# A change to a kernel

A Trainium2 kernel in raw Bass. Each change is traced through the code before it is run; then its result is given, and at the end why.

## The inputs

From the reference program:

~~~python
kernel_name = 'mk_hybrid_d2_jaxref_r8_68a1e7'
~~~

The reference program's inputs, by name, type and shape:

~~~text
L0_attn_a_x: float32 [2, 512, 256]
L0_attn_a_Wq: float32 [256, 2048]
L0_attn_a_Wk: float32 [256, 2048]
L0_attn_a_Wv: float32 [256, 2048]
L0_attn_a_Wo: float32 [2048, 256]
L0_attn_a_betas: float32 [1, 16, 1, 128]
L0_attn_b_Wq: float32 [256, 2048]
L0_attn_b_bq: float32 [2048]
L0_attn_b_Wk: float32 [256, 2048]
L0_attn_b_bk: float32 [2048]
L0_attn_b_Wv: float32 [256, 2048]
L0_attn_b_bv: float32 [2048]
L0_attn_b_Wo: float32 [2048, 256]
L0_attn_b_bo: float32 [256]
L0_ffn_gate_w: float32 [8, 256]
L0_ffn_shared_gate_w: float32 [1, 256]
L0_ffn_shared_gate_up_w: float32 [1408, 256]
L0_ffn_shared_down_w: float32 [256, 704]
L0_ffn_w13: float32 [8, 352, 256]
L0_ffn_w2: float32 [8, 256, 176]
L1_attn_a_Wq: float32 [256, 256]
L1_attn_a_bq: float32 [256]
L1_attn_a_Wk: float32 [64, 256]
L1_attn_a_bk: float32 [64]
L1_attn_a_Wv: float32 [64, 256]
L1_attn_a_bv: float32 [64]
L1_attn_a_Wo: float32 [256, 256]
L1_attn_a_bo: float32 [256]
L1_attn_b_Wq: float32 [256, 256]
L1_attn_b_Wk: float32 [256, 64]
L1_attn_b_Wv: float32 [256, 64]
L1_attn_b_Wout: float32 [256, 256]
L1_ffn_gate_w: float32 [8, 256]
L1_ffn_w1: float32 [8, 256, 352]
L1_ffn_w2: float32 [8, 176, 256]
L1_ffn_sw1: float32 [176, 256]
L1_ffn_sw2: float32 [176, 256]
L1_ffn_sw3: float32 [256, 176]
~~~

## The kernel

This version passes the check below. Parts that the changes do not touch are left out, as marked.

~~~python
from contextlib import ExitStack
import concourse.bass as bass
from concourse import mybir
ALU = mybir.AluOpType
ACT = mybir.ActivationFunctionType
AX = mybir.AxisListType
F32 = mybir.dt.float32
F32R = mybir.dt.float32r
BF16 = mybir.dt.bfloat16
U32 = mybir.dt.uint32
I32 = mybir.dt.int32
P = 128
B, S, D = 2, 512, 256
TOK = B * S
NT = TOK // P
TB = S // P
DC = D // P
HALF = 512
# ... lines 19 to 21 left out
N_EXP, TOP_K, INTER = 8, 2, 176
# ... lines 23 to 27 left out
SH_COLS = SH_DOWN + D
EXP_DOWN = 2 * DC * INTER
EXP_COLS = EXP_DOWN + 2 * D
ROWS = TOP_K * NT
XG_RING, Y_RING = 12, 8
E_PART = EXP_COLS // 2
# ... lines 34 to 40 left out
def f32(ap):
    return ap.bitcast(F32)
def spread(ap, n):
    return ap.unsqueeze(len(ap.shape)).broadcast_to([*ap.shape, n])
# ... lines 45 to 48 left out
        self.engine, self.sem, self.n = engine, sem, 0
# ... lines 50 to 53 left out
def product(pe, out, stationary, moving, first, last):
    (sh, sl), (mh, ml) = stationary, moving
    pe.matmul(out, sh, mh, start=first, stop=False, skip_group_check=True)
    pe.matmul(out, sh, ml, start=False, stop=False, skip_group_check=True)
    return pe.matmul(out, sl, mh, start=False, stop=last, skip_group_check=True)
# ... lines 59 to 77 left out
        self.res = res
# ... lines 79 to 96 left out
        at = slice(half * TB, (half + 1) * TB)
# ... lines 98 to 105 left out
class Norm:
    def __init__(self, nc, ctx, sem, name, res, banks, xn=None, by_segment=False, measured="",
                 by_run=False):
        sb = lambda what, shape: ctx.enter_context(nc.sbuf_tensor(f"{name}_{what}", shape, F32))
        self.res, self.banks, self.by_segment, self.measured, self.by_run = res, banks, by_segment, measured, by_run
        self.xn = sb("xn", [P, NT, D]) if xn is None else xn
# ... lines 112 to 124 left out
        x, res = self.res.x, self.res
# ... lines 126 to 144 left out
    def turn(self, pe, k, j, tile, c):
        rows = self.xn[:, tile, c * P:(c + 1) * P]
        if self.by_run:
            to = self.banks[k].rearrange("p (m g n) -> p g m n", g=GROUPS, n=RUN)[:, j, :, :]
            return pe.matmul(to, rows, self.res.by_token[:].rearrange("p (m n) -> p m n", n=RUN), start=True, stop=True,
                             skip_group_check=True)
# ... lines 151 to 179 left out
def ffn_stage(nc, name, res, shared, experts, gate_w, routing, scratch, owner_is_gated, renormalise, measured, out, held_hi=None):
# ... lines 181 to 184 left out
    with ExitStack() as ctx:
        sem = ctx.enter_context(Semaphores(nc, name))
        sb = lambda what, shape, dt=F32: ctx.enter_context(nc.sbuf_tensor(f"{name}_{what}", shape, dt))
        def first_of(what, shape):
            with nc.sbuf_tensor(f"{name}_{what}", shape, F32) as first:
                return first
        banks = [ctx.enter_context(nc.psum_tensor(f"{name}_bank{i}", [P, HALF], F32)) for i in range(8)]
# ... lines 192 to 194 left out
        norm = Norm(nc, ctx, sem, f"{name}_ln", res, [b[:] for b in banks[4:8]], measured=measured)
# ... lines 196 to 198 left out
        w_hi, w_lo = sb("w_hi", [P, held, SH_COLS], F32R), sb("w_lo", [P, held, SH_COLS], F32R)
# ... lines 200 to 208 left out
        earlier, ones, slot_iota = (sb(what, [P, P], BF16) for what in ("earlier", "ones", "slot_iota"))
# ... lines 210 to 221 left out
        probs, row_sum = sb("probs", [P, NT, N_EXP]), sb("row_sum", [P, NT])
# ... lines 223 to 228 left out
        before = sb("before", [P, 2, N_EXP, N_EXP])
        base, upto = sb("base", [P, N_EXP]), sb("upto", [P, N_EXP])
        slot, mine = sb("slot", [P, NT, N_EXP]), sb("mine", [P, TOP_K, NT, N_EXP])
# ... lines 232 to 283 left out
        def _(sp):
# ... lines 285 to 298 left out
            rows = y_rows[0:ROWS * P, :].rearrange("(k t p) d -> p k t d", k=TOP_K, p=P)
# ... lines 300 to 534 left out
        def _(act):
# ... lines 536 to 596 left out
            def x_out(i):
# ... lines 598 to 600 left out
                act.activation(xe_hi[:, i % 2, :], xt_bank[i % 2][:, 0:D], ACT.Copy).then_inc(xe_hi_done, 1)
# ... lines 602 to 606 left out
            def h_out(i):
# ... lines 608 to 610 left out
                act.activation(he_hi[0:IHALF, i % 2, :], ht_bank[i % 2][0:IHALF, 0:D], ACT.Copy).then_inc(he_hi_done, 1)
            def y_out(i):
# ... lines 613 to 615 left out
                act.activation(y[:, i % Y_RING, :], y_bank[i % 2][:, 0:D], ACT.Copy).then_inc(y_done, 1)
# ... lines 617 to 636 left out
        def _(dve):
            then = Chain(dve, step)
            def low(n):
                hi, lo = halves(n)
                dve.wait_ge(raw_hi_done, n + 1)
                dve.tensor_tensor(lo, raw[:, n % 3, :], f32(hi), ALU.subtract).then_inc(raw_lo_done, 1)
            def h_of(n, half):
# ... lines 644 to 650 left out
                dve.tensor_tensor(h_of_chunk(n)[k, half, :], up_rows[k, :], silu_of_chunk(n)[k, half, :], ALU.mult).then_inc(h_done, 1)
            def h_low(n, half):
# ... lines 653 to 656 left out
                dve.tensor_tensor(h_lo[k, n % 2, at], h_of_chunk(n)[k, half, :], f32(h_hi[k, n % 2, at]),
                                  ALU.subtract).then_inc(h_lo_done, 1)
# ... lines 659 to 661 left out
            dve.tensor_tensor(gate_lo[:], gate_raw[:], f32(gate_hi[:]), ALU.subtract).then_inc(gate_split, 1)
# ... lines 663 to 682 left out
            dve.tensor_tensor(shifted[:], logits[:, :, 0:N_EXP], top8[:, :, 0:1].broadcast_to([P, NT, N_EXP]),
                              ALU.subtract).then_inc(shifted_done, 1)
# ... lines 685 to 701 left out
            dve.tensor_tensor(tile_hit[:, :, 2, :], tile_iota.unsqueeze(1).broadcast_to([P, ROWS, TILES]),
                              spread(in_tile[:], TILES), ALU.is_equal).then_inc(tile_hit_done, 1)
# ... lines 704 to 713 left out
            dve.scalar_tensor_tensor(spare[:], found[:, 2, :], 1.0, spare_row, ALU.subtract, ALU.mult).then_inc(spare_done, 1)
# ... lines 715 to 758 left out
            def add_tiles(n):
# ... lines 760 to 762 left out
                for k in range(by_vector):
                    for t in (2 * n, 2 * n + 1):
                        if k:
                            dve.wait_ge(y_added, 2 * by_vector * n + 2 * (k - 1) + t % 2 + 1)
                        dve.scalar_tensor_tensor(res.x[:, t, :], yg[:, k, t, :], token_w[:, t, k:k + 1], res.x[:, t, :],
                                                 ALU.mult, ALU.add).then_inc(y_added, 1)
# ... lines 769 to 780 left out
            def choose():
                for k in range(TOP_K):
                    last = dve.tensor_tensor(mine[:, k, :, :], hit[:, k, :, :], probs[:], ALU.mult)
                then(last)
                then(dve.tensor_reduce(chosen[:].rearrange("p t k -> p k t"), mine[:], AX.X, ALU.add))
            def weigh():
                if renormalise:
# ... lines 788 to 790 left out
                    then(dve.tensor_tensor(token_w[:], chosen[:], spread(row_sum[:], TOP_K), ALU.mult))
                else:
                    then(dve.tensor_copy(token_w[:], chosen[:]))
            def diagonal(half):
                some = slice(half * TB, (half + 1) * TB)
                dve.tensor_tensor(weight_diagonal[:, some, :], res.ident[:].unsqueeze(1).broadcast_to([P, TB, P]), spread(token_w[:, some, 1], P),
                                  ALU.mult).then_inc(diagonal_done, 1)
# ... lines 798 to 805 left out
            def h_of_tile(i):
# ... lines 807 to 809 left out
                dve.tensor_tensor(h_e[:, i % 2, :], u_bank[i % 2][:, INTER:2 * INTER], silu_e[:, i % 2, :],
                                  ALU.mult).then_inc(h_e_done, 1)
            def low_x(i):
                dve.wait_ge(xe_hi_done, i + 1)
                dve.tensor_tensor(xe_lo[:, i % 2, :], xt_bank[i % 2][:, 0:D], f32(xe_hi[:, i % 2, :]), ALU.subtract).then_inc(xe_lo_done, 1)
            def low_h(i):
                dve.wait_ge(he_hi_done, i + 1)
                dve.tensor_tensor(he_lo[0:IHALF, i % 2, :], ht_bank[i % 2][0:IHALF, 0:D], f32(he_hi[0:IHALF, i % 2, :]),
                                  ALU.subtract).then_inc(he_lo_done, 1)
# ... lines 819 to 870 left out
HEADS, DH = 16, 128
GROUP = 4
GROUPS = HEADS // GROUP
WIDE = GROUP * DH
UNIT_OF_ROW = (0, 0, 1, 2)
UNIT_ROWS = ((0, 1), (2,), (3,))
ROW_AT = (0, P, 0, 0)
def wide_stage(nc, name, res, t, by_run):
    scale = 1.0 / DH ** 0.5
    with ExitStack() as ctx:
        sem = ctx.enter_context(Semaphores(nc, name))
        sb = lambda what, shape, dt=F32: ctx.enter_context(nc.sbuf_tensor(f"{name}_{what}", shape, dt))
        banks = [ctx.enter_context(nc.psum_tensor(f"{name}_bank{i}", [P, HALF], F32)) for i in range(8)]
        acc, s_bank, t_bank, o_bank, fill_bank = banks[:2], banks[2:4], banks[4:6], banks[6], banks[7]
# ... lines 885 to 905 stand in the diff
        w_loaded = [sem(f"w_loaded{p}") for p in "kvo"]
        w_hi_done = sem("w_hi_done")
        w_split = [sem(f"w_split{p}") for p in "kvo"]
        bias_loaded, bk_loaded, bv_loaded, bq_scaled = sem("bias_loaded"), sem("bk_loaded"), sem("bv_loaded"), sem("bq_scaled")
        k_ready, v_ready, q_ready = sem("k_ready"), sem("v_ready"), sem("q_ready")
        k_done, v_done, q_done = sem("k_done"), sem("v_done"), sem("q_done")
        scores_ready, max_done, exp_done, inverse_done, probs_done = (
            sem("scores_ready"), sem("max_done"), sem("exp_done"), sem("inverse_done"), sem("probs_done"))
# ... lines 914 to 919 stand in the diff
        group_w = (t["wb_k"], t["wb_v"], t["wb_o"])
        Q_FILLS = 8
        K_FILLS, V_FILLS = [("k", f) for f in range(4)], [("v", f) for f in range(4)]
        Q_ALL = [("q", f) for f in range(Q_FILLS)]
        FILLS_OF = (Q_ALL + K_FILLS + V_FILLS, K_FILLS + V_FILLS)
        FIRST_FILLS = K_FILLS + Q_ALL
        first_values = (fill_bank, o_bank, *t_bank)
        def score_bank(h, r):
            return s_bank[(3 * h + UNIT_OF_ROW[r]) % 2][:, ROW_AT[r]:ROW_AT[r] + (r + 1) * P]
        def turned_bank(h, u):
            return t_bank[(3 * h + u) % 2]
# ... lines 931 to 936 left out
        def fills_of_step(i, b, h, more):
# ... lines 938 to 941 left out
            mine = [(i + b, 1 - b, kind, f) for kind, f in fills[n * h:n * (h + 1)]]
            return [[one] for one in mine] if n == 4 else [[mine[0]], [], [mine[1]], []]
        sem.clear_past()
        block = ctx.enter_context(nc.Block())
        @block.sync
        def _(sp):
# ... lines 948 to 962 stand in the diff
                sp.dma_start(bq[:], t["bb_q"]).then_inc(bias_loaded, 16)
            load(0, load_queries)
            sp.dma_start(bo[:], t["bb_o"].partition_broadcast(P)).then_inc(bias_loaded, 16)
# ... lines 966 to 984 left out
        def _(pool):
            norm.gpsimd(pool)
            def split(i, some):
                for p in some:
# ... lines 989 to 1004 stand in the diff
            pool.wait_ge(bias_loaded, 32)
            if by_run:
# ... lines 1007 to 1023 stand in the diff
            keep_busy(pe, res, acc[0][:], 7)
            norm.tensor(pe)
            keep_busy(pe, res, acc[0][:], 7)
            pe.wait_ge(norm.lo_done, norm.ready(1 if by_run else 0))
            def weights(p, c, at, n):
                w = slice(c * WIDE + at, c * WIDE + at + n)
                return w_hi[:, p, w], w_lo[:, p, w]
            def fill(i, b, kind, f, bank):
                both = lambda c, at: (res.xh[:, c, at], res.xl[:, c, at])
                if kind == "k":
                    if f == 0:
                        pe.wait_ge(w_split[0], i + 1)
                    for c in range(DC):
                        last = product(pe, bank[:], weights(0, c, f * DH, DH), both(c, slice(b * S, (b + 1) * S)),
                                       c == 0, c == DC - 1)
                    last.then_inc(k_ready, 1)
                if kind == "q":
                    for j in range(2):
                        sub = slice((2 * f + j) * DH, (2 * f + j + 1) * DH)
                        for c in range(DC):
                            both_batches = tuple(x[:, c, :].rearrange("p (b n) -> p b n", b=B)[:, :, bass.ds(i * P, P)]
                                                 for x in (res.xh, res.xl))
                            last = product(pe, bank[:, j * B * P:(j + 1) * B * P], (wq_hi[:, c, sub], wq_lo[:, c, sub]),
                                           both_batches, j == 0 and c == 0, c == DC - 1)
                    last.then_inc(q_ready, 1)
                if kind == "v":
                    if f == 0:
                        pe.wait_ge(w_split[1], i + 1)
                    for c in range(DC):
                        last = product(pe, bank[:], both(c, slice(b * S + f * P, b * S + (f + 1) * P)),
                                       weights(1, c, 0, WIDE), c == 0, c == DC - 1)
                    last.then_inc(v_ready, 1)
            def next_fills(fills):
# ... lines 1057 to 1065 stand in the diff
                        read, n = v_done, 4 * U
                    pe.wait_ge(read, n)
                    fill(i, b, kind, f, fill_bank)
            def scores(b, h, n, u):
                if u == 2:
# ... lines 1071 to 1078 stand in the diff
            def turn(h, n, u):
                if u == 2:
                    pe.wait_ge(probs_t_done, 3 * n + 1)
                for r in UNIT_ROWS[u]:
# ... lines 1083 to 1089 stand in the diff
                for j in range(TB):
                    last = pe.matmul(o_bank[:, j * P:S], v[:, b, j, h * DH:(h + 1) * DH], probs_t[:, j, j * P:S],
                                     start=j == 0, stop=j == TB - 1, skip_group_check=True)
                last.then_inc(o_ready, 1)
            def project_out(h, n):
                pe.wait_ge(o_lo_done, n + 1)
                for j in range(TB):
                    at = slice(j * P, (j + 1) * P)
                    last = product(pe, acc[j // 2][:, j % 2 * D:(j % 2 + 1) * D], (o_hi[:, at], o_lo[:, at]),
                                   (w_hi[:, 2, h * D:(h + 1) * D], w_lo[:, 2, h * D:(h + 1) * D]), h == 0 and j % 2 == 0,
                                   h == GROUP - 1)
                last.then_inc(out_done, 1)
            def unit(i, b, more):
                U = B * i + b
                for h in range(GROUP):
                    n = GROUP * U + h
                    head_after = (b, h + 1, n + 1) if h + 1 < GROUP else (1 - b, 0, n + 1)
                    follows = more or h + 1 < GROUP
                    fills = fills_of_step(i, b, h, more)
                    if h and not more:
                        keep_busy(pe, res, fill_bank[:], 4)
# ... lines 1111 to 1117 stand in the diff
                    else:
                        keep_busy(pe, res, fill_bank[:], 8)
                    turn(h, n, 2)
                    if follows:
# ... lines 1122 to 1124 left out
                    if h == 0:
                        pe.wait_ge(v_done, TB * U + TB)
# ... lines 1127 to 1133 left out
                    if h == 0:
                        pe.wait_ge(acc_read, signals(2 * U))
                        pe.wait_ge(w_split[2], i + 1)
                    if not follows:
                        keep_busy(pe, res, fill_bank[:], 4)
# ... lines 1139 to 1145 stand in the diff
                if kind == "q" and f in (0, Q_FILLS // 2):
                    pe.wait_ge(wq_split, 1 if f == 0 else 2)
                if g >= 4:
                    pe.wait_ge(evacuated[FIRST_FILLS[g - 4][0]], FIRST_FILLS[g - 4][1] + 1)
                fill(0, 0, kind, f, ring[g % 4])
            for f in (0, 1):
                fill(0, 0, "v", f, first_values[f])
            pe.wait_ge(q_done, Q_FILLS)
# ... lines 1154 to 1158 left out
            pe.wait_ge(v_done, TB)
            keep_busy(pe, res, o_bank[:], 5)
            units(pe, unit)
            keep_busy(pe, res, fill_bank[:], 9)
        @block.scalar
# ... lines 1164 to 1170 stand in the diff
            act.activation(w_hi[:, 0, :], w_raw[:, 0, :], ACT.Copy).then_inc(k_hi_done, 1)
            norm.high_part(act, 2)
            norm.high_part(act, 3)
# ... lines 1174 to 1184 stand in the diff
                act.wait_ge(turned, 3 * n + u + 1)
                for r in UNIT_ROWS[u]:
                    from_ = turned_bank(h, u)[:, ROW_AT[r]:ROW_AT[r] + (r + 1) * P].rearrange("p (j q) -> p j q", q=P)
                    last = act.activation(probs_t[:, 0:r + 1, r * P:(r + 1) * P], from_, ACT.Copy)
                last.then_inc(probs_t_done, 1)
            def unit(i, b, more):
                U = B * i + b
                for h in range(GROUP):
# ... lines 1193 to 1195 left out
                    def next_fills(fills):
                        for i1, b1, kind, f in fills:
                            if kind == "k":
# ... lines 1199 to 1204 stand in the diff
                        exponentials(*after, 0)
                    turned_back(h, n, 2)
                    if follows:
# ... lines 1208 to 1210 left out
                    act.activation(o_hi[:], o_bank[:], ACT.Copy).then_inc(o_hi_done, 1)
# ... lines 1212 to 1214 left out
                    next_fills(fills[2] + fills[3])
            act.wait_ge(bk_loaded, 16)
            for f in range(GROUP):
# ... lines 1218 to 1223 stand in the diff
                exponentials(0, 0, u)
            units(act, unit)
        @block.vector
        def _(dve):
# ... lines 1228 to 1231 left out
            norm.low_part(dve, 0)
            norm.low_part(dve, 1)
            dve.wait_ge(k_hi_done, 1)
# ... lines 1235 to 1244 stand in the diff
            def evacuated(i, b, kind, f, bank):
# ... lines 1246 to 1257 stand in the diff
                    dve.wait_ge(v_ready, TB * (B * i + b) + f + 1)
                    dve.tensor_tensor(v[:, b, f, :], bank[:], bv[:], ALU.add).then_inc(v_done, 1)
            def row_max(h, n, u):
                dve.wait_ge(scores_ready, 3 * n + u + 1)
                for r in UNIT_ROWS[u]:
                    dve.tensor_reduce(neg_max[:, 4 * h + r:4 * h + r + 1], score_bank(h, r), AX.X, ALU.max,
                                      negate=True).then_inc(max_done, 1)
            def normalise(h, n, u):
                for r in UNIT_ROWS[u]:
                    one = row_sum[:, 4 * h + r:4 * h + r + 1]
# ... lines 1268 to 1274 stand in the diff
                for t in range(half * TB, (half + 1) * TB):
# ... lines 1276 to 1281 stand in the diff
                    dve.tensor_tensor(two, acc[a][:].rearrange("p (t d) -> p t d", d=D), two, ALU.add).then_inc(acc_read, 1)
            def unit(i, b, more):
                U = B * i + b
                for h in range(GROUP):
# ... lines 1286 to 1288 left out
                    def next_fills(fills):
                        for one in fills:
                            evacuated(*one, fill_bank)
# ... lines 1292 to 1298 left out
                    dve.tensor_tensor(o_lo[:], o_bank[:], f32(o_hi[:]), ALU.subtract).then_inc(o_lo_done, 1)
# ... lines 1300 to 1302 left out
                        normalise(*after, 2)
                    next_fills(fills[2] + fills[3])
                    if not more and h == 1:
# ... lines 1306 to 1312 stand in the diff
                row_max(0, 0, u)
            for f in (2, 3):
                evacuated(0, 0, "v", f, first_values[f])
            for u in (0, 1):
# ... lines 1317 to 1323 stand in the diff
PER_KV = Q_HEADS // KV_HEADS
SLOT = P // KV_HEADS
GQ_COLS = DC * P + D
GK_COLS = 2 * DC * P
WHOLE = 2 * P
def causal_gqa_stage(nc, name, res, t, held_hi):
    RING = 4
    with ExitStack() as ctx:
        sem = ctx.enter_context(Semaphores(nc, name))
        sb = lambda what, shape, dt=F32: ctx.enter_context(nc.sbuf_tensor(f"{name}_{what}", shape, dt))
        pairs = [ctx.enter_context(nc.psum_tensor(f"{name}_pair{i}", [P, 2, HALF], F32)) for i in range(RING)]
        norm = Norm(nc, ctx, sem, f"{name}_ln", res, [pairs[k // 2][:, k % 2, :] for k in range(NHALF * DC)], measured="first")
# ... lines 1336 to 1338 left out
        w_raw = sb("w_raw", [P, PER_KV, GQ_COLS])
        w_hi, w_lo = sb("w_hi", [P, PER_KV, GQ_COLS], F32R), sb("w_lo", [P, PER_KV, GQ_COLS], F32R)
        turn_q, turn_k = sb("turn_q", [P, S]), sb("turn_k", [P, S])
        columns, bv = sb("columns", [P, PER_KV + 4]), sb("bv", [P, P])
        bq, bk = columns[:, 0:PER_KV], columns[:, PER_KV:PER_KV + 1]
        low_rows, high_rows, shift_rows = (columns[:, PER_KV + 1 + n:PER_KV + 2 + n] for n in range(3))
        ident, pick = sb("ident_r", [P, P], F32R), sb("pick", [P, P], F32R)
        k = sb("k", [P, TOK])
        k_hi, k_lo, k_shift = (sb(what, [P, TOK], F32R) for what in ("k_hi", "k_lo", "k_shift"))
        v = sb("v", [P, NT, P])
        q, q_hi = sb("q", [P, S]), sb("q_hi", [P, S], F32R)
# ... lines 1350 to 1357 left out
        kv_hi_done, kv_split, wq_hi_done, wq_split, wo_hi_done, wo_split = (
            sem("kv_hi_done"), sem("kv_split"), sem("wq_hi_done"), sem("wq_split"), sem("wo_hi_done"), sem("wo_split"))
        shift_cleared, picks_made = sem("shift_cleared"), sem("picks_made")
        k_ready, k_rotated, k_hi_done, k_lo_done, k_shift_done = (
            sem("k_ready"), sem("k_rotated"), sem("k_hi_done"), sem("k_lo_done"), sem("k_shift_done"))
        v_ready, v_done = sem("v_ready"), sem("v_done")
        q_ready, q_rotated, q_hi_done, q_split = sem("q_ready"), sem("q_rotated"), sem("q_hi_done"), sem("q_split")
# ... lines 1365 to 1380 left out
        def ring_order():
            both = lambda kind, U, n, some=(0, 1): [(kind, U, n, h) for h in some]
            order = [("norm", 0), ("norm", 1), ("keys", 0), ("q", 0), ("values", 0)]
# ... lines 1384 to 1405 left out
        ring = ring_order()
        place = {step: n for n, step in enumerate(ring)}
# ... lines 1408 to 1415 left out
        def read(step):
# ... lines 1417 to 1419 left out
            if kind == "keys":
                return k_rotated, B
            if kind == "values":
                return v_done, at[0] + 1
# ... lines 1424 to 1433 left out
        def _(sp):
            sp.dma_start(kv_raw[:], t["wc_kv"]).then_inc(kv_loaded, 16)
            whole = t["wc_q"].rearrange("c p n -> p c n")
            sp.dma_start(w_raw[:, :, wq], whole[:, :, wq]).then_inc(wq_loaded, 16)
# ... lines 1438 to 1440 left out
            sp.dma_start(w_raw[:, :, wo], whole[:, :, wo]).then_inc(wo_loaded, 16)
            for one in range(N_EXP):
                sp.dma_start(f32(held_hi[:, one, :]), t["experts1_parts"][0][one]).then_inc(held_loaded, 16)
            sp.wait_ge(held_loaded, 16 * N_EXP)
        @block.gpsimd
        def _(pool):
            norm.gpsimd(pool)
            pool.wait_ge(norm.normed, NT)
            pool.wait_ge(wq_hi_done, 1)
            for c in range(PER_KV):
                pool.tensor_tensor(w_lo[:, c, wq], w_raw[:, c, wq], f32(w_hi[:, c, wq]), ALU.subtract).then_inc(wq_split, 1)
            pool.memset(f32(shift[:]), 0.0).then_inc(shift_cleared, 1)
            pool.wait_ge(wo_hi_done, 1)
            pool.tensor_tensor(w_lo[:, :, wo], w_raw[:, :, wo], f32(w_hi[:, :, wo]), ALU.subtract).then_inc(wo_split, 1)
            following.root(pool, 0)
        @block.tensor
        def _(pe):
# ... lines 1458 to 1460 left out
            def take(*step):
                if place[step] >= RING:
                    pe.wait_ge(*read(ring[place[step] - RING]))
                return held(*step)
            def keys(b):
# ... lines 1466 to 1480 left out
            def project_q(U):
                b, c = divmod(U, PER_KV)
                pe.wait_ge(wq_split, c + 1)
# ... lines 1484 to 1487 left out
                last.then_inc(q_ready, 1)
            def natural(U, r):
                to = [take("natural", U, r, h) for h in range(2)]
                b = U // PER_KV
                if r == 3:
                    pe.wait_ge(q_split, U + 1)
                    pe.wait_ge(k_lo_done, b + 1)
# ... lines 1495 to 1499 left out
                for g in range(KV_HEADS):
                    last = pe.matmul(to[g // 2][:, g % 2, r * P:n], res.ident_bf[:], res.causal[:], start=False, stop=True,
                                     skip_group_check=True)
                    if g % 2:
                        last.then_inc(nat_ready, 1)
            def shift_queries(U):
# ... lines 1506 to 1511 left out
                for r in range(TB):
                    last = pe.matmul(to[:, r * P:(r + 1) * P], shift[:, r, :], ident[:], start=False, stop=True,
                                     skip_group_check=True)
                last.then_inc(shift_ready, 1)
            def scores_of(U, j, g, part, to):
# ... lines 1517 to 1519 left out
                pe.matmul(to[:, g % 2, 0:n], k_part[slot(g), at], q_part[slot(g), :], start=part == 0, stop=False,
                          skip_group_check=True)
# ... lines 1522 to 1527 left out
            def step(U, x):
# ... lines 1529 to 1533 left out
                if x == 0:
                    pe.wait_ge(q_split, V + 1)
                    pe.wait_ge(k_lo_done, b + 1)
                queries_shifted(U, j)
                for part in range(2):
                    for g in range(KV_HEADS):
                        if g // 2 == p:
                            pe.matmul(for_max[:, g % 2, 0:n], q_both[slot(g), V % 3, r * P:n],
                                      (k_hi, k_lo)[part][slot(g), b * S:b * S + n], start=part == 0, stop=False,
                                      skip_group_check=True)
                        else:
                            scores_of(U, j, g, part, for_exp)
                for g in (2 * p, 2 * p + 1):
                    last = pe.matmul(for_max[:, g % 2, r * P:n], res.ident_bf[:], res.causal[:], start=False, stop=True,
                                     skip_group_check=True)
# ... lines 1549 to 1562 left out
            def attend(U, j):
                b = U // PER_KV
                pe.wait_ge(exp_done, scores_count(U, j, 0))
                if j == 0:
                    take("att", U)
                    pe.wait_ge(v_done, b + 1)
# ... lines 1569 to 1705 left out
        def _(dve):
# ... lines 1707 to 1713 left out
                dve.scalar_tensor_tensor(k[:, batch(b)], held("keys", 0)[:, b, :], bk, turn_k[:],
                                         ALU.add, ALU.mult).then_inc(k_rotated, 1)
# ... lines 1716 to 1723 left out
            def add_ones(b):
                dve.wait_ge(v_ready, b + 1)
                from_ = held("values", b)[:].rearrange("p a (t n) -> p (a t) n", n=WHOLE)[:, :, 0:P]
# ... lines 1727 to 1770 left out
            def add_to_stream(n):
                b = OUTS[n][0] // PER_KV
                mine = res.x[:, b * TB:(b + 1) * TB, :]
# ... lines 1774 to 1842 left out
def rms_gqa_stage(nc, name, res, t):
    with ExitStack() as ctx:
        sem = ctx.enter_context(Semaphores(nc, name))
        sb = lambda what, shape, dt=F32: ctx.enter_context(nc.sbuf_tensor(f"{name}_{what}", shape, dt))
        banks = [ctx.enter_context(nc.psum_tensor(f"{name}_bank{i}", [P, HALF], F32)) for i in range(8)]
        acc, s_bank, o_banks, sum_bank = banks[:2], banks[2:6], banks[6:8], banks[7]
        norm = Norm(nc, ctx, sem, f"{name}_ln", res, [b[:] for b in s_bank], measured="first")
# ... lines 1850 to 1853 left out
        w_raw = sb("w_raw", [P, PER_KV, GQ_COLS])
        w_hi, w_lo = sb("w_hi", [P, PER_KV, GQ_COLS], F32R), sb("w_lo", [P, PER_KV, GQ_COLS], F32R)
# ... lines 1856 to 1865 left out
        k_hi, k_lo = sb("k_hi", [P, TOK], F32R), sb("k_lo", [P, TOK], F32R)
        q_hi, q_both = sb("q_hi", [P, S], F32R), sb("q_both", [P, 2, S], F32R)
# ... lines 1868 to 1874 left out
        kv_loaded, w_loaded, loaded = sem("kv_loaded"), sem("w_loaded"), sem("loaded")
        kv_hi_done, kv_split, wq_hi_done, wq_split, wo_hi_done, wo_split = (
# ... lines 1877 to 1880 left out
        v_ready, v_done, sums_read, rms_step, rms_done = (
# ... lines 1882 to 1884 left out
        k_hi_done, k_lo_done, q_hi_done, q_split = sem("k_hi_done"), sem("k_lo_done"), sem("q_hi_done"), sem("q_split")
# ... lines 1886 to 1898 left out
        def ring(m):
# ... lines 1900 to 1954 left out
        def _(pe):
# ... lines 1956 to 2024 left out
            def scores(s, h):
# ... lines 2026 to 2029 left out
                keys = slice(b * S + j * P, b * S + (j + 1) * P)
# ... lines 2031 to 2100 left out
        def _(act):
# ... lines 2102 to 2128 left out
            for s in range(TB * UNITS):
# ... lines 2130 to 2135 left out
                for g in range(KV_HEADS):
                    act.wait_ge(scores_ready, 4 * s + g + 1)
                    act.activation(exps[:, s % 2, g, :], s_bank[g][:], ACT.Exp,
                                   scale=rms[:, b, 1, j:j + 1]).then_inc(exp_done, 1)
# ... lines 2140 to 2272 left out
SEG = 64
PAIRS = S // (2 * SEG)
SEGS = S // SEG
# ... lines 2276 to 2279 left out
SLOTS = 3 + HEADS // GROUP
def recurrent_stage(nc, name, res, t):
    scale = 1.0 / DH ** 0.5
    with ExitStack() as ctx:
        sem = ctx.enter_context(Semaphores(nc, name))
        sb = lambda what, shape, dt=F32: ctx.enter_context(nc.sbuf_tensor(f"{name}_{what}", shape, dt))
        def first_of(what, shape):
            with nc.sbuf_tensor(f"{name}_{what}", shape, F32) as first:
# ... lines 2288 to 2293 left out
        norm = Norm(nc, ctx, sem, f"{name}_ln", res, [w[:] for w in work],
                    flat[:, (SEGS + 1) * WIDE - NT * D:].rearrange("p (t d) -> p t d", d=D), True)
        w_hi = sb("w_hi", [P, SLOTS, DC * WIDE], F32R)
        w_raw = first_of("w_raw", [P, SLOTS, DC * WIDE])
        w_lo = sb("w_lo", [P, SLOTS, DC * WIDE], F32R)
# ... lines 2299 to 2311 left out
        probs, probs_t = sb("probs", [P, 2, SEGS, SEG]), sb("probs_t", [P, PAIRS, P])
# ... lines 2313 to 2315 left out
        expert_split = ExpertSplit(nc, ctx, sem, name, res, t["experts0"], t["experts0_parts"], E_PART)
        w_loaded = [sem(f"w_loaded{i}") for i in range(SLOTS)]
        w_split = [sem(f"w_split{i}") for i in range(SLOTS)]
# ... lines 2319 to 2322 left out
        k_ready, q_ready, kq_read, sigma_done = sem("k_ready"), sem("q_ready"), sem("kq_read"), sem("sigma_done")
        v_ready, v_done, sigma_turned, sigma_k_done = sem("v_ready"), sem("v_done"), sem("sigma_turned"), sem("sigma_k_done")
# ... lines 2325 to 2852 left out
class ExpertSplit:
    def __init__(self, nc, ctx, sem, name, res, experts, parts, columns):
        sb = lambda what, dt: ctx.enter_context(nc.sbuf_tensor(f"{name}_{what}", [P, columns], dt))
        self.res, self.experts, self.parts, self.columns = res, experts, parts, columns
        self.hi, self.lo = sb("e_hi", F32R), sb("e_lo", F32R)
        self.loaded, self.hi_done, self.lo_done, self.stored = (
            sem("e_raw_loaded"), sem("e_hi_done"), sem("e_lo_done"), sem("e_stored"))
    def piece(self, pool, n, expert, at, first=False):
        cols = slice(at, at + self.columns)
        of = lambda whole: whole[bass.ds(expert, 1), :, cols].rearrange("a p n -> (a p) n")
        if not first:
            pool.wait_ge(self.stored, 32 * n)
        pool.dma_start(f32(self.lo[:]), of(self.experts)).then_inc(self.loaded, 16)
        pool.wait_ge(self.loaded, 16 * n + 16)
        half = self.columns // 2
        for h in range(2):
            some = slice(h * half, (h + 1) * half)
            pool.tensor_tensor(self.hi[:, some], f32(self.lo[:, some]), self.res.zero[:].broadcast_to([P, half]), ALU.add).then_inc(self.hi_done, 1)
        for h in range(2):
            some = slice(h * half, (h + 1) * half)
            pool.wait_ge(self.hi_done, 2 * n + h + 1)
            pool.tensor_tensor(self.lo[:, some], f32(self.lo[:, some]), f32(self.hi[:, some]), ALU.subtract).then_inc(self.lo_done, 1)
        pool.dma_start(of(self.parts[0]), f32(self.hi[:])).then_inc(self.stored, 16)
        pool.wait_ge(self.lo_done, 2 * n + 2)
        pool.dma_start(of(self.parts[1]), f32(self.lo[:])).then_inc(self.stored, 16)
    def end(self, pool, n):
        pool.wait_ge(self.stored, 32 * n)
class Residual:
    def __init__(self, nc, ctx):
        sb = lambda what, shape, dt=F32: ctx.enter_context(nc.sbuf_tensor(what, shape, dt))
        self.x = sb("x", [P, NT, D])
        self.xh, self.xl = sb("xn_t_hi", [P, DC, TOK], F32R), sb("xn_t_lo", [P, DC, TOK], F32R)
        self.ident, self.by_token = sb("ident", [P, P]), sb("by_token", [P, P])
# ... lines 2886 to 2888 left out
        self.zero = sb("zero", [P, 1])
# ... lines 2890 to 2894 left out
        sem = ctx.enter_context(Semaphores(nc, "start"))
# ... lines 2896 to 2920 left out
def build_program(nc, t, out, stages=STAGES):
    with ExitStack() as ctx:
        res = Residual(nc, ctx)
# ... lines 2924 to 2927 left out
        rows = [nc.dram_tensor("normed_rows", (TOK, D), F32, kind="Internal").ap(),
                nc.dram_tensor("expert_rows", ((ROWS + TILES) * P, D), F32, kind="Internal").ap()]
# ... lines 2930 to 2932 left out
        for n, kind in enumerate(stages):
# ... lines 2934 to 2954 left out
        at = slice(k * P, min((k + 1) * P, len(gate)))
# ... lines 2956 to 2973 left out
    at = 0
# ... lines 2975 to 2980 left out
    earlier = (some[:, None] < some[None, :]).astype(np.float32)
# ... lines 2982 to 3043 left out
    both = np.concatenate([np.cos(theta) + np.sin(theta)] * 2, 1).astype(np.float32)
# ... lines 3045 to 3070 left out
~~~

## The check

Each version is built for the chip and then run in the instruction-level simulator with its race detector on. The run must end, and the outputs must be finite and agree with the reference within bounds. A version can fail by a data race, a semaphore race, a deadlock, NaN or inf, wrong values, a read of memory that it has not written, or a refusal by the build. The simulator fills memory that was never written with NaN and refuses most reads of bytes that still belong to an earlier tile. The race detector takes semaphore waits and drains, with what follows from them, as order. Queue order serves between TensorE's matmuls and transposes, except in the row-tile case below; on another engine it does not order a compute instruction's write after an earlier compute instruction's read, whatever the distance. It also counts as data races, when nothing orders them, two engines on one PSUM bank and 32-partition quadrant, reads included; two matmuls from different row tiles of one tiling mode into one bank and quadrant; and two Pool instructions in which different Q7 cores both read or both write the same 16 partitions, the cores being counted from each operand's start partition. A wait on an engine's compute instruction covers its earlier compute instructions. Most reads of SBUF or PSUM bytes last written under another tensor's name are refused, padding included.

## Change 1, to the kernel above

~~~diff
--- before.py
+++ after.py
@@ -885,21 +885,26 @@
         ring = (*s_bank, *t_bank)
         norm = Norm(nc, ctx, sem, f"{name}_ln", res, [b[:] for b in ring], measured="first", by_run=by_run)
         following = Moments(sem, "next_ln", res)
-        scratch = sb("scratch", [P, 2 * TB, HALF])
-        wq_raw = scratch[:].rearrange("p (c a) n -> p c (a n)", c=DC)
-        probs = scratch[:].rearrange("p (u r) n -> p u r n", u=2)
-        probs_t = sb("probs_t", [P, TB, HALF])
+        HEAD_PROBS = TB * (TB + 1) // 2 * P
+        scratch = sb("scratch", [P, 2 * HEAD_PROBS + TB * HALF])
+        wq_raw = scratch[:, 0:DC * HEADS * DH].rearrange("p (c n) -> p c n", c=DC)
+        probs_t = scratch[:, 2 * HEAD_PROBS:2 * HEAD_PROBS + TB * HALF].rearrange("p (j n) -> p j n", n=HALF)
+        def probs(h, r, first, last):
+            at = h % 2 * HEAD_PROBS + r * (r + 1) // 2 * P
+            return scratch[:, at + first:at + last]
         wq_hi, wq_lo = sb("wq_hi", [P, DC, HEADS * DH], F32R), sb("wq_lo", [P, DC, HEADS * DH], F32R)
-        w_raw = sb("w_raw", [P, 3, DC * WIDE])
+        w_raw = sb("w_raw", [P, 2, DC * WIDE])
         w_hi, w_lo = sb("w_hi", [P, 3, DC * WIDE], F32R), sb("w_lo", [P, 3, DC * WIDE], F32R)
         bq, bk, bv = sb("bq", [P, HEADS]), sb("bk", [P, GROUP]), sb("bv", [P, WIDE])
         bo = sb("bo", [P, D])
-        q_next = sb("q_next", [P, GROUP * S])
-        q, k, v = sb("q", [P, B, GROUP * S]), sb("k", [P, B, GROUP, S]), sb("v", [P, B, TB, WIDE])
+        q_next = norm.xn[:].rearrange("p t d -> p (t d)")
+        q_hi, q_lo = sb("q_hi", [P, B, GROUP * S], F32R), sb("q_lo", [P, B, GROUP * S], F32R)
+        k_hi, k_lo = sb("k_hi", [P, B, GROUP, S], F32R), sb("k_lo", [P, B, GROUP, S], F32R)
+        v = sb("v", [P, B, TB, WIDE])
         neg_max, row_sum = sb("neg_max", [P, 4 * GROUP]), sb("row_sum", [P, 4 * GROUP])
         o_hi, o_lo = sb("o_hi", [P, S], F32R), sb("o_lo", [P, S], F32R)
         if by_run:
-            expert_split = ExpertSplit(nc, ctx, sem, name, res, t["experts1"], t["experts1_parts"], E_PART)
+            expert_split = ExpertSplit(nc, ctx, sem, name, res, t["experts1"], t["experts1_parts"], E_PART // 2)
         wq_loaded = [sem(f"wq_loaded{a}") for a in range(2)]
         q_half = lambda a: slice(a * HEADS // 2 * DH, (a + 1) * HEADS // 2 * DH)
         wq_hi_done, wq_split = sem("wq_hi_done"), sem("wq_split")
@@ -914,6 +919,7 @@
         turned, probs_t_done = sem("turned"), sem("probs_t_done")
         o_ready, o_hi_done, o_lo_done, out_done = sem("o_ready"), sem("o_hi_done"), sem("o_lo_done"), sem("out_done")
         k_hi_done, q_moved = sem("k_hi_done"), sem("q_moved")
+        k_lo_done, q_hi_done = sem("k_lo_done"), sem("q_hi_done")
         bo_added, acc_read, exp_first = sem("bo_added"), sem("acc_read"), sem("exp_first")
         exp_of_zero = sb("exp_of_zero", [P, 1])
         x_stored, x_back = sem("x_stored"), sem("x_back")
@@ -948,15 +954,15 @@
             def load(i, between=None):
                 sp.wait_ge(k_done, B * GROUP * i)
                 sp.dma_start(bk[:], t["bb_k"][bass.ds(i, 1), :, :].rearrange("a p n -> (a p) n")).then_inc(bk_loaded, 16)
-                sp.wait_ge(w_split[0], i)
+                sp.wait_ge(w_split[2], i)
                 sp.dma_start(w_raw[:, 0, :], group_w[0][bass.ds(i, 1), :, :].rearrange("a p n -> (a p) n")).then_inc(w_loaded[0], 16)
                 if between is not None:
                     between()
                 sp.wait_ge(v_done, B * TB * i)
                 sp.dma_start(bv[:], t["bb_v"][bass.ds(i, 1), :].rearrange("a n -> (a n)").partition_broadcast(P)).then_inc(bv_loaded, 16)
                 for p in (1, 2):
-                    sp.wait_ge(w_split[p], i)
-                    sp.dma_start(w_raw[:, p, :], group_w[p][bass.ds(i, 1), :, :].rearrange("a p n -> (a p) n")).then_inc(w_loaded[p], 16)
+                    sp.wait_ge(*((w_split[1], i) if p == 1 else (w_split[0], i + 1)))
+                    sp.dma_start(w_raw[:, p % 2, :], group_w[p][bass.ds(i, 1), :, :].rearrange("a p n -> (a p) n")).then_inc(w_loaded[p], 16)
             def load_queries():
                 for a in range(2):
                     sp.dma_start(wq_raw[:, :, q_half(a)], t["wb_q"][:, :, q_half(a)]).then_inc(wq_loaded[a], 16)
@@ -989,16 +995,18 @@
                     used = (k_ready, v_ready, out_done)[p]
                     pool.wait_ge(used, B * GROUP * i)
                     pool.wait_ge(w_loaded[p], 16 * i + 16)
-                    pool.tensor_tensor(w_hi[:, p, :], w_raw[:, p, :], res.zero[:].broadcast_to([P, DC * WIDE]),
+                    pool.tensor_tensor(w_hi[:, p, :], w_raw[:, p % 2, :], res.zero[:].broadcast_to([P, DC * WIDE]),
                                        ALU.add).then_inc(w_hi_done, 1)
                     pool.wait_ge(w_hi_done, 3 * i + p)
-                    pool.tensor_tensor(w_lo[:, p, :], w_raw[:, p, :], f32(w_hi[:, p, :]),
+                    pool.tensor_tensor(w_lo[:, p, :], w_raw[:, p % 2, :], f32(w_hi[:, p, :]),
                                        ALU.subtract).then_inc(w_split[p], 1)
             def move_q(i):
                 pool.wait_ge(scores_ready, 3 * B * GROUP * i)
                 pool.wait_ge(q_done, Q_FILLS * (i + 1))
-                pool.tensor_tensor(q[:, 1, :], q_next[:], res.zero[:].broadcast_to([P, GROUP * S]),
+                pool.tensor_tensor(q_hi[:, 1, :], q_next, res.zero[:].broadcast_to([P, GROUP * S]),
                                    ALU.add).then_inc(q_moved, 1)
+                pool.wait_ge(q_moved, 2 * i + 1)
+                pool.tensor_tensor(q_lo[:, 1, :], q_next, f32(q_hi[:, 1, :]), ALU.subtract).then_inc(q_moved, 1)
             split(0, (1, 2))
             move_q(0)
             pool.wait_ge(norm.normed, NT)
@@ -1007,17 +1015,17 @@
                 pool.wait_ge(x_back, 16 * 2 * B)
             pool.tensor_tensor(res.x[:], res.x[:], bo[:].unsqueeze(1).broadcast_to([P, NT, D]), ALU.add).then_inc(bo_added, 1)
             if by_run:
-                for n in range(4):
-                    expert_split.piece(pool, n, n // 2, n % 2 * E_PART, n == 0)
+                for n in range(8):
+                    expert_split.piece(pool, n, n // 4, n % 4 * (E_PART // 2), n == 0)
             for i in range(1, GROUPS):
                 for p in range(3):
                     split(i, (p,))
                     if by_run and p < 2:
-                        for n in range(4 * i + 2 * p, 4 * i + 2 * p + 2):
-                            expert_split.piece(pool, n, n // 2, n % 2 * E_PART)
+                        for n in range(8 * i + 4 * p, 8 * i + 4 * p + 4):
+                            expert_split.piece(pool, n, n // 4, n % 4 * (E_PART // 2))
                 move_q(i)
             if by_run:
-                expert_split.end(pool, 2 * N_EXP)
+                expert_split.end(pool, 4 * N_EXP)
             following.root(pool, 0)
         @block.tensor
         def _(pe):
@@ -1057,9 +1065,9 @@
                 for i, b, kind, f in fills:
                     U = B * i + b
                     if f:
-                        read, n = {"k": (k_done, 4 * U + f), "q": (q_done, Q_FILLS * i + f), "v": (v_done, 4 * U + f)}[kind]
+                        read, n = {"k": (k_lo_done, 4 * U + f), "q": (q_done, Q_FILLS * i + f), "v": (v_done, 4 * U + f)}[kind]
                     elif kind == "v":
-                        read, n = k_done, 4 * U + 4
+                        read, n = k_lo_done, 4 * U + 4
                     elif kind == "k" and b == 0:
                         read, n = q_done, Q_FILLS * (i + 1)
                     else:
@@ -1071,8 +1079,9 @@
                     pe.wait_ge(exp_done, 4 * n + 2)
                 for r in UNIT_ROWS[u]:
                     to = score_bank(h, r)
-                    pe.matmul(to, q[:, b, h * S + r * P:h * S + (r + 1) * P], k[:, b, h, 0:(r + 1) * P],
-                              start=r == UNIT_ROWS[u][0], stop=False, skip_group_check=True)
+                    rows, keys = slice(h * S + r * P, h * S + (r + 1) * P), slice(0, (r + 1) * P)
+                    product(pe, to, (q_hi[:, b, rows], q_lo[:, b, rows]), (k_hi[:, b, h, keys], k_lo[:, b, h, keys]),
+                            r == UNIT_ROWS[u][0], False)
                     last = pe.matmul(to[:, r * P:(r + 1) * P], res.ident_bf[:], res.causal[:],
                                      start=False, stop=True, skip_group_check=True)
                 last.then_inc(scores_ready, 1)
@@ -1083,7 +1092,7 @@
                     pe.wait_ge(probs_done, 4 * n + r + 1)
                     for j in range(r + 1):
                         at = ROW_AT[r] + j * P
-                        last = pe.transpose(turned_bank(h, u)[:, at:at + P], probs[:, h % 2, r, j * P:(j + 1) * P], res.ident[:])
+                        last = pe.transpose(turned_bank(h, u)[:, at:at + P], probs(h, r, j * P, (j + 1) * P), res.ident[:])
                 last.then_inc(turned, 1)
             def attend(b, h, n):
                 pe.wait_ge(probs_t_done, 3 * n + 3)
@@ -1111,7 +1120,7 @@
                     turn(h, n, 0)
                     turn(h, n, 1)
                     if h + 1 == GROUP and more and b == 0:
-                        pe.wait_ge(q_moved, i + 1)
+                        pe.wait_ge(q_moved, 2 * i + 2)
                     if follows:
                         pe.wait_ge(exp_done, 4 * n + 3)
                         scores(*head_after, 0)
@@ -1139,7 +1148,7 @@
                     if more or h + 1 == GROUP:
                         project_out(h, n)
                     next_fills(fills[3])
-            evacuated = {"k": k_done, "q": q_done, "v": v_done}
+            evacuated = {"k": k_lo_done, "q": q_done, "v": v_done}
             for g, (kind, f) in enumerate(FIRST_FILLS):
                 if g == 2:
                     pe.wait_ge(norm.lo_done, norm.ready(1))
@@ -1164,7 +1173,7 @@
         def _(act):
             def high_q(a):
                 act.wait_ge(wq_loaded[a], 16)
-                act.activation(wq_hi[:, :, q_half(a)], wq_raw[:, :, q_half(a)], ACT.Copy).then_inc(wq_hi_done, 1)
+                act.activation(wq_hi[:, :, q_half(a)], wq_raw[:, :, q_half(a)], ACT.Copy, scale=scale).then_inc(wq_hi_done, 1)
             norm.high_part(act, 0)
             norm.high_part(act, 1)
             act.wait_ge(w_loaded[0], 16)
@@ -1174,11 +1183,18 @@
             high_q(0)
             def k_evacuated(U, b, f, bank):
                 act.wait_ge(k_ready, GROUP * U + f + 1)
-                act.activation(k[:, b, f, :], bank[:], ACT.Identity, bias=bk[:, f:f + 1]).then_inc(k_done, 1)
+                act.activation(k_hi[:, b, f, :], bank[:], ACT.Identity, bias=bk[:, f:f + 1]).then_inc(k_done, 1)
+            def high_queries(i, f, bank):
+                act.wait_ge(q_ready, Q_FILLS * i + f + 1)
+                for j in range(2):
+                    s = 2 * f + j
+                    last = act.activation(q_hi[:, 0, :].rearrange("p (t s) -> p s t", s=HEADS)[:, s, :],
+                                          bank[:, j * B * P:j * B * P + P], ACT.Identity, bias=bq[:, s:s + 1])
+                last.then_inc(q_hi_done, 1)
             def exponentials(h, n, u):
                 for r in UNIT_ROWS[u]:
                     act.wait_ge(max_done, 4 * n + max(r, 1) + 1)
-                    act.activation(probs[:, h % 2, r, 0:(r + 1) * P], score_bank(h, r), ACT.Exp,
+                    act.activation(probs(h, r, 0, (r + 1) * P), score_bank(h, r), ACT.Exp,
                                    bias=neg_max[:, 4 * h + r:4 * h + r + 1],
                                    accum_out=row_sum[:, 4 * h + r:4 * h + r + 1]).then_inc(exp_done, 1)
             def turned_back(h, n, u):
@@ -1199,6 +1215,8 @@
                                 if f == 0:
                                     act.wait_ge(bk_loaded, 16 * i1 + 16)
                                 k_evacuated(B * i1 + b1, b1, f, fill_bank)
+                            if kind == "q":
+                                high_queries(i1, f, fill_bank)
                     turned_back(h, n, 0)
                     turned_back(h, n, 1)
                     if follows:
@@ -1218,6 +1236,9 @@
                 k_evacuated(0, 0, f, ring[f])
                 if f == 1:
                     high_q(1)
+            act.wait_ge(bq_scaled, 1)
+            for f in range(Q_FILLS):
+                high_queries(0, f, ring[(GROUP + f) % 4])
             act.activation(exp_of_zero[:], res.zero[:], ACT.Exp).then_inc(exp_first, 1)
             act.wait_ge(wq_split, 2)
             for u in range(3):
@@ -1235,10 +1256,18 @@
             dve.tensor_tensor(w_lo[:, 0, :], w_raw[:, 0, :], f32(w_hi[:, 0, :]), ALU.subtract).then_inc(w_split[0], 1)
             norm.low_part(dve, 2)
             norm.low_part(dve, 3)
+            def low_keys(U, b, f, bank):
+                dve.wait_ge(k_done, GROUP * U + f + 1)
+                dve.scalar_tensor_tensor(k_lo[:, b, f, :], bank[:], bk[:, f:f + 1], f32(k_hi[:, b, f, :]),
+                                         ALU.add, ALU.subtract).then_inc(k_lo_done, 1)
             for a in range(2):
                 dve.wait_ge(wq_hi_done, a + 1)
-                dve.tensor_tensor(wq_lo[:, :, q_half(a)], wq_raw[:, :, q_half(a)], f32(wq_hi[:, :, q_half(a)]),
-                                  ALU.subtract).then_inc(wq_split, 1)
+                dve.scalar_tensor_tensor(wq_lo[:, :, q_half(a)], wq_raw[:, :, q_half(a)], scale, f32(wq_hi[:, :, q_half(a)]),
+                                         ALU.mult, ALU.subtract).then_inc(wq_split, 1)
+                if a == 0:
+                    dve.wait_ge(bk_loaded, 16)
+                    for f in range(2):
+                        low_keys(0, 0, f, ring[f])
             dve.wait_ge(bias_loaded, 32)
             dve.tensor_scalar(bq[:], bq[:], scale, None, ALU.mult).then_inc(bq_scaled, 1)
             dve.wait_ge(bq_scaled, 1)
@@ -1246,12 +1275,17 @@
                 if kind == "q":
                     dve.wait_ge(q_ready, Q_FILLS * i + f + 1)
                     subs = slice(2 * f, 2 * f + 2)
-                    for b1, to in ((0, q[:, 0, :]), (1, q_next[:])):
-                        last = dve.scalar_tensor_tensor(
-                            to.rearrange("p (t s) -> p s t", s=HEADS)[:, subs, :],
-                            bank[:].rearrange("p (s b t) -> p s b t", s=2, b=B)[:, :, b1, :], scale,
-                            spread(bq[:, subs], P), ALU.mult, ALU.add)
+                    from_ = bank[:].rearrange("p (s b t) -> p s b t", s=2, b=B)
+                    dve.tensor_tensor(q_next.rearrange("p (t s) -> p s t", s=HEADS)[:, subs, :], from_[:, :, 1, :],
+                                      spread(bq[:, subs], P), ALU.add)
+                    dve.wait_ge(q_hi_done, Q_FILLS * i + f + 1)
+                    for j in range(2):
+                        mine = lambda x: x[:, 0, :].rearrange("p (t s) -> p s t", s=HEADS)[:, 2 * f + j, :]
+                        last = dve.scalar_tensor_tensor(mine(q_lo), from_[:, j, 0, :], bq[:, 2 * f + j:2 * f + j + 1],
+                                                        f32(mine(q_hi)), ALU.add, ALU.subtract)
                     last.then_inc(q_done, 1)
+                if kind == "k":
+                    low_keys(B * i + b, b, f, bank)
                 if kind == "v":
                     if f == 0:
                         dve.wait_ge(bv_loaded, 16 * i + 16)
@@ -1268,7 +1302,7 @@
                     dve.wait_ge(exp_done, 4 * n + r + 1)
                     dve.reciprocal(one, one).then_inc(inverse_done, 1)
                     dve.wait_ge(inverse_done, 4 * n + r + 1)
-                    mine = probs[:, h % 2, r, 0:(r + 1) * P]
+                    mine = probs(h, r, 0, (r + 1) * P)
                     dve.tensor_scalar(mine, mine, one, None, ALU.mult).then_inc(probs_done, 1)
             def measure(half, rows_final):
                 dve.wait_ge(acc_read, rows_final)
@@ -1276,6 +1310,7 @@
                     following.stats(dve, t)
                 following.moments(dve, half)
             def add_to_stream(U, b):
+                dve.wait_ge(bo_added, 1)
                 dve.wait_ge(out_done, GROUP * (U + 1))
                 for a in range(2):
                     two = res.x[:, b * TB + 2 * a:b * TB + 2 * a + 2, :]
@@ -1306,7 +1341,8 @@
                         measure(0, signals(2 * U))
                 add_to_stream(U, b)
             for g, (kind, f) in enumerate(FIRST_FILLS):
-                evacuated(0, 0, kind, f, ring[g % 4])
+                if kind == "q" or f >= 2:
+                    evacuated(0, 0, kind, f, ring[g % 4])
             for f in (0, 1):
                 evacuated(0, 0, "v", f, first_values[f])
             for u in (0, 1):
@@ -1317,7 +1353,6 @@
                 normalise(0, 0, u)
             row_max(0, 0, 2)
             normalise(0, 0, 2)
-            dve.wait_ge(bo_added, 1)
             units(dve, unit)
             measure(1, signals(2 * B * GROUPS))
 Q_HEADS, KV_HEADS, HD = 16, 4, 16
~~~

### Trace

**Step 1. The diff, hunk by hunk.**
- Buffers: `scratch` becomes flat and holds `wq_raw`, triangular `probs` and `probs_t`. `w_raw` has 2 slots. `q_next` aliases `norm.xn`. `q` and `k` become hi/lo pairs. ExpertSplit gets `E_PART // 2`.
- Semaphores: `k_lo_done` and `q_hi_done` are added.
- sync: the `w_raw` load waits change, and slot is `p % 2`. The `bk` wait is unchanged.
- Pool: `split` uses slot `p % 2`. `move_q` writes `q_hi` and `q_lo`, two increments of `q_moved`. There are 32 expert pieces.
- PE: fills wait on `k_lo_done`, scores use `product`, transposes use `probs(...)`, and the `q_moved` wait is `2 * i + 2`.
- ACT: `wq_hi` is scaled, `k_evacuated` writes `k_hi`, and the new `high_queries` reads q banks and writes `q_hi`.
- DVE: `low_keys` is new, `wq_lo` is scaled, the q evacuation is split into three instructions, and the `bo_added` wait moves into `add_to_stream`.

**Step 2. Scratch layout.** HEAD_PROBS = 4·5/2·128 = 1280, so `scratch` has 2560 + 2048 = 4608 floats. `wq_raw` covers 0 to 4095, `probs` 0 to 2559, `probs_t` 2560 to 4607. Can probabilities overwrite `wq_raw` while it is read? ACT executes `act.wait_ge(wq_split, 2)` before the first exponential, and the second `wq_lo` on DVE waits `wq_hi_done` 2, so both readers are finished. Row r of `probs` starts at r(r+1)/2·128 and has (r+1)·128 columns: 0, 128, 384, 768, ending at 1280. The transposes read j ≤ r only, and attend reads `probs_t[:, j, j*P:S]`, which r ≥ j wrote. No unwritten byte is read there.

**Step 3. Space.** Change in bytes per partition: scratch and `probs_t` 24576 → 18432, `w_raw` −4096, `q_next` −8192, q +16384, k +16384, expert split 4864 → 2432. The net is +11904. The larger visible buffers add as follows: residual 25600, scratch 18432, wq 32768, w_raw 8192, w_hi/lo 24576, biases 3152, q 32768, k 32768, v 16384, o 4096, expert 2432, xn 8192; total 209360. The Trainium skill's SBUF page leaves about 208 KiB, 212992 bytes. Small constants are left out, so the total cannot be completed; the sum above fits, with about 3,400 bytes over.

**Step 4. `w_raw` slots.** Group 0: slot 0 takes p=0, then p=2 after `w_split[0]` ≥ 1, which DVE raises after reading slot 0, itself after `k_hi_done`. Group 1: slot 0 waits `w_split[2]` ≥ 1, slot 1 waits `w_split[1]` ≥ 1. Group 3 likewise waits 3. Pool splits 0, 1, 2 in order and loads come in the same order, so there is no cycle. The `bo` load, queued behind the p=2 load, needs `w_split[0]` 1, which DVE gives before its own `bias_loaded` wait.

**Step 5. Expert pieces.** EXP_COLS = 704 + 512 = 1216, and a part is 304 with halves of 152. Pieces 0 to 7 come first, then 8i+4p to 8i+4p+3 for p = 0, 1: up to 31 at i=3. `end` waits 32·32 increments, matching 32 pieces of 32.

**Step 6. `q_next` and `q_moved`.** Does DVE write `norm.xn` while PE still reads it? DVE waits on `q_ready`, whose PE instruction follows the norm turns, so those are covered. `move_q(0)` raises `q_moved` to 1, waits `2 * 0 + 1`, then to 2. PE waits 2i+2 before the b=1 scores, and only later issues the q fills of group i+1, so the next `q_next` write follows both Pool reads. `scores_ready` 24i covers the earlier reads of `q_hi[:, 1]`.

**Step 7. First fills, deadlock?** PE k0 to k3 go to ring banks 0 to 3. ACT runs `high_q(0)`, k0, k1, `high_q(1)`, k2, k3. DVE does `wq_lo` a=0, then `low_keys` 0 and 1 (needing `k_done` 1 and 2), then a=1 (needing `wq_hi_done` 2), then `bq_scaled`, then `low_keys` 2 and 3. PE's q0 needs `wq_split` 1 and `k_lo_done` 1. All of these arrive. ACT's `bq_scaled` wait is met before DVE reaches q. The order is acyclic.

**Step 8. The q banks, two readers.** q0 lands in `ring[0]`. ACT: `act.wait_ge(q_ready, Q_FILLS * i + f + 1)`, then two activations reading `bank[:, j * B * P:j * B * P + P]`. DVE: `dve.wait_ge(q_ready, Q_FILLS * i + f + 1)`, then at once `dve.tensor_tensor(q_next..., from_[:, :, 1, :], ...)`. Does anything order the two? The DVE wait `dve.wait_ge(q_hi_done, ...)` stands after that tensor_tensor, and so protects only the two later scalar_tensor_tensor reads. ACT's earlier `bq_scaled` wait concerns a DVE instruction before it. For f=0 both engines are released by `q_ready` = 1 alone. The columns are disjoint (batch 0 against batch 1), yet both lie in one 2 KiB bank on all four quadrants. The Trainium skill's PSUM page states that ScalarE reads against VectorE reads on one bank and quadrant collide, disjoint columns included, and the check counts reads. For f=1 `q_ready` = 2 does the same; for f=7 it is 8. In later groups the pair meets on `fill_bank` with 8i+f+1. The k path differs: `low_keys` reads only after `k_done`, so it is ordered. This one is not, and is a data race.

**Step 9. `bk`.** `low_keys` now reads `bk[:, f:f + 1]` after `k_done`, while sync's `sp.wait_ge(k_done, B * GROUP * i)` precedes the DMA into `bk`. At i=1, `k_done` = 8 releases both the DMA and DVE's last `low_keys` of group 0. No printed wait on `k_lo_done` stands on sync. This is a second unordered pair, later in the run.

**Step 10. Values.** `wq_hi` and `wq_lo` both carry `scale`, and `bq` is scaled before ACT reads it. `product(..., False)` is closed by the causal matmul with stop. The moved `bo_added` wait stands before the first `res.x` update. No numeric fault appears.

**Step 11. Weighing.** Step 8 is met first, at the first q fill, and holds on every schedule, since no semaphore separates the reads. Step 9 is of the same kind but later. The unfinished space sum is the only rival. The forecast is a data race through a PSUM bank conflict between ACT's `high_queries` and DVE's `q_next` evacuation.

Verdict before the run: it fails with a data race (chance of passing: 5 in 100).

### Result

The version failed with a data race.

~~~text
PsumBankConflict: PSUM bank conflict (core 0): DVE READ(s2_bank2) and the earlier Activation READ(s2_bank2) both use PSUM bank 2, partitions 0-31, and nothing orders them: the earlier instruction is Activation instruction #681 and engine DVE is only synchronized with Activation instructions through #679.
Prior Instruction I-10244 : ACT Activation out=[dt.float32r@s2_q_hi_set+1:[[4096, 128], [16, 128]]] in=[dt.float32@s2_bank2_set+256:[[512, 128], [1, 128]], dt.float32@s2_bq_set+1:[[16, 128], [1, 1]], 1, 0] func=ActivationFunctionType.Identity  update:S[s2_q_hi_done]++1
Current Instruction I-10842 : DVE TensorTensor wait:S[s2_q_ready]>=1 out=[dt.float32@s2_ln_xn_set:[[2048, 128], [1, 2], [16, 128]]] in=[dt.float32@s2_bank2_set+128:[[512, 128], [256, 2], [1, 128]], dt.float32@s2_bq_set:[[16, 128], [1, 2], [0, 128]]] op=AluOpType.add 
~~~

## Trying a fix

Step 8 found this fault. `s2_bank2` is `ring[0]`; the reads of I-10244 (offset 256, `bq` column 1) and I-10842 (offset 128) are `high_queries` and the `q_next` evacuation for f=0. DVE must wait on `q_hi_done` before that first read. Step 9's `bk` reload is unordered too and needs `k_lo_done`.

~~~diff
--- before.py
+++ after.py
@@ -953,5 +953,5 @@
         def _(sp):
             def load(i, between=None):
-                sp.wait_ge(k_done, B * GROUP * i)
+                sp.wait_ge(k_lo_done, B * GROUP * i)
                 sp.dma_start(bk[:], t["bb_k"][bass.ds(i, 1), :, :].rearrange("a p n -> (a p) n")).then_inc(bk_loaded, 16)
                 sp.wait_ge(w_split[2], i)
@@ -1277,7 +1277,7 @@
                     subs = slice(2 * f, 2 * f + 2)
                     from_ = bank[:].rearrange("p (s b t) -> p s b t", s=2, b=B)
+                    dve.wait_ge(q_hi_done, Q_FILLS * i + f + 1)
                     dve.tensor_tensor(q_next.rearrange("p (t s) -> p s t", s=HEADS)[:, subs, :], from_[:, :, 1, :],
                                       spread(bq[:, subs], P), ALU.add)
-                    dve.wait_ge(q_hi_done, Q_FILLS * i + f + 1)
                     for j in range(2):
                         mine = lambda x: x[:, 0, :].rearrange("p (t s) -> p s t", s=HEADS)[:, 2 * f + j, :]
~~~

Every DVE read of a query bank now follows both ACT reads, and PE refills the bank only after `q_done`. The `bk` DMA now follows all eight `low_keys` of each group, which themselves follow ACT's reads. No count or buffer changes. ACT's signal never needs the moved DVE instruction, so no new cycle appears. The remaining risk is a fault hidden behind the first one, in left-out fill ordering or in the values. Chance of passing: 85 in 100.

The patched version passed the check.

The run confirms that moving the `q_hi_done` wait removes the bank conflict and that no other fault stops the check; the patched version was not run on a chip. This cures the fault: both ACT reads now finish before the first DVE read. It gives up the forbidden overlap of those reads on one bank. The `bk` hunk is a separate repair, and no run tested it alone.

## Why change 1 failed

The deciding rule is in the check: two engines on one PSUM bank and quadrant need an order, even when both only read. The Trainium skill's PSUM page supports it for trn2: overlapping ScalarE and VectorE reads raise `PSUM_COLLISION`, disjoint columns included, and mostly return wrong data.

Before the change DVE alone read the q banks, so `q_ready` was enough. A chip would be harmed whenever the two reads overlap (not run).

The trace in hindsight. The forecast before the first run was right. Step 8 decided it, and it holds. Step 3 could not complete the space total because constants are left out; the run reached the simulator, so the build found room. Step 6 leans on left-out norm and `fills_of_step` lines. Step 9's second fault follows from the printed waits, but sync's lines 966 to 984 are left out and could hold another order, no message names the fault, and it was not run alone. The patched version does not have it, because sync waits `k_lo_done` there.

To carry over. When a change makes a second engine read a PSUM bank and quadrant after the same ready signal, check that one reader's first access, even at disjoint columns, is ordered after the other engine's last read. When a buffer gains a later reader, check that the wait guarding its reload counts that reader.
